# A change to a kernel

A Trainium2 kernel in Tile for eight cores. Each change is traced through the code before it is run; then its result is given, and at the end why.

## The inputs

From the reference program:

~~~python
kernel_name = 'mk_seq_postln_d1_jaxref_r8_c66989'
~~~

The reference program's inputs, by name, type and shape, before any split over the cores:

~~~text
L0_attn_x: bfloat16 [2, 1024, 128]
L0_attn_qkv_w: bfloat16 [384, 128]
L0_attn_qkv_b: bfloat16 [384]
L0_attn_out_w: bfloat16 [128, 128]
L0_attn_out_b: bfloat16 [128]
L0_ffn_ln1_weight: bfloat16 [128]
L0_ffn_ln1_bias: bfloat16 [128]
L0_ffn_ln2_weight: bfloat16 [128]
L0_ffn_ln2_bias: bfloat16 [128]
L0_ffn_qkv_weight: bfloat16 [256, 128]
L0_ffn_proj_weight: bfloat16 [128, 128]
L0_ffn_router_weight: bfloat16 [128, 8]
L0_ffn_moe_w1: bfloat16 [8, 128, 512]
L0_ffn_moe_w2: bfloat16 [8, 512, 128]
~~~

## The kernel

This version passes the check below.

~~~python
import numpy as np
import ml_dtypes
import concourse.bass as bass
import concourse.tile as tile
from concourse import mybir
from concourse.kernels.custom_comms.mesh import tile_mesh_allgather_device
F32 = mybir.dt.float32
BF16 = mybir.dt.bfloat16
ACTF = mybir.ActivationFunctionType
OP = mybir.AluOpType
AX = mybir.AxisListType
GROUPS = [list(range(8))]
EPS = 1e-5
CAP = 640.0
def input_shard_spec():
    return {}
def _slots(c):
    pair = (c & 4) | ((c & 2) ^ 2)
    quad = (c & 4) ^ 4
    return [c, c ^ 1, pair, pair + 1, quad, quad + 1, quad + 2, quad + 3]
def _tables():
    bf = ml_dtypes.bfloat16
    slopes = 0.5 ** np.arange(16, dtype=np.float64)
    idx = np.arange(128)
    eye = np.eye(128)
    upper = (idx[:, None] < idx[None, :]).astype(np.float64)
    center = eye - 1.0 / 128.0
    head = ((idx[:, None] // 8) == np.arange(16)[None, :]).astype(np.float64)
    first = np.concatenate([eye, head], axis=1).astype(bf)
    sq = np.concatenate([upper, np.ones((128, 128)), center], axis=1).astype(bf)
    dec = np.exp(-slopes[None, :, None] * np.abs(idx[:, None, None] - idx[None, None, :]))
    dec = dec.reshape(128, 2048).astype(bf)
    fq = np.stack([np.exp(-slopes[None, :] * (128 - idx[:, None])), np.exp(-slopes[None, :] * idx[:, None]), np.ones((128, 16))], axis=2)
    stat = fq.reshape(128, 48).astype(np.float32)
    per = np.zeros((8, 128, 224 + 8), np.float32)
    for c in range(8):
        f = np.zeros((128, 7, 16, 2))
        for t, j in enumerate(_slots(c)[1:]):
            if j > c:
                f[:, t, :, 0] = np.exp(-slopes[None, :] * (128 * (j - c - 1) + idx[:, None]))
            else:
                f[:, t, :, 1] = np.exp(-slopes[None, :] * (128 * (c - j) - idx[:, None]))
        per[c, :, :224] = f.reshape(128, 224)
        per[c, :, 224:232] = (np.arange(8) < c).astype(np.float32)
    return first, sq, dec, stat, per
def kernel(tc, ins, outs):
    nc = tc.nc
    out = outs[0]
    ins = {k: v[:] for k, v in ins.items()}
    x = ins["L0_attn_x"]
    first_np, sq_np, dec_np, stat_np, per_np = _tables()
    first_d = nc.inline_tensor(first_np, name="tab_first")
    sq_d = nc.inline_tensor(sq_np, name="tab_sq")
    dec_d = nc.inline_tensor(dec_np, name="tab_dec")
    stat_d = nc.inline_tensor(stat_np, name="tab_stat")
    per_d = nc.inline_tensor(per_np, name="tab_per")
    pid = nc.sync.partition_id()
    PE, ACT, DVE, POOL = (mybir.EngineType.PE, mybir.EngineType.Activation, mybir.EngineType.DVE, mybir.EngineType.Pool)
    with (
        nc.allow_non_contiguous_dma("small vectors"),
        nc.allow_low_precision("bf16 matmul operands"),
        tc.sbuf_pool(name="const", bufs=1) as cp,
        tc.sbuf_pool(name="work", bufs=2) as wp,
        tc.sbuf_pool(name="probs", bufs=4) as pp,
        tc.psum_pool(name="ps_s", bufs=2) as ps_s,
        tc.psum_pool(name="ps_a", bufs=2) as ps_a,
        tc.psum_pool(name="ps_m", bufs=2) as ps_m,
    ):
        def ct(shape, dt, name):
            return cp.tile(shape, dt, name=name)
        def wt(shape, dt, name):
            return wp.tile(shape, dt, name=name, tag=name)
        def mt(shape, dt, name):
            return ps_m.tile(shape, dt, name=name, tag="m")
        first = ct([128, 144], BF16, "first")
        nc.scalar.dma_start(out=first[:], in_=first_d[:])
        ident, head = first[:, 0:128], first[:, 128:144]
        qw_n = ct([128, 3, 128], BF16, "qw_n")
        nc.scalar.dma_start(out=qw_n[:], in_=ins["L0_attn_qkv_w"].rearrange("(a p) d -> p a d", p=128))
        qbr = ct([1, 16, 3, 8], BF16, "qbr")
        nc.scalar.dma_start(out=qbr[:].rearrange("p h e d -> p (h e d)"), in_=ins["L0_attn_qkv_b"].unsqueeze(0))
        sq = ct([128, 384], BF16, "sq")
        nc.scalar.dma_start(out=sq[:], in_=sq_d[:])
        upper, ones, center = (sq[:, i * 128:(i + 1) * 128] for i in range(3))
        c2 = (pid & 4) + 2 - (pid & 2)
        c4 = 4 - (pid & 4)
        c1 = (pid & 6) + 1 - (pid & 1)
        xo_n = [ct([128, 128], BF16, f"xo_n{b}") for b in range(2)]
        nc.sync.dma_start(out=xo_n[0][:], in_=x[0, bass.ds(pid * 128, 128), :])
        xn1 = ct([128, 2, 128], BF16, "xn1")
        nc.sync.dma_start(out=xn1[:], in_=x[:, bass.ds(c1 * 128, 128), :].rearrange("b p d -> p b d"))
        xn2 = [ct([128, 2, 128], BF16, f"xn2{b}") for b in range(2)]
        xn4 = [ct([128, 4, 128], BF16, f"xn4{b}") for b in range(2)]
        per = ct([128, 232], F32, "per")
        dec = ct([128, 2, 1024], BF16, "dec")
        for b in range(2):
            nc.sync.dma_start(out=xn2[b][:], in_=x[b, bass.ds(c2 * 128, 256), :].rearrange("(n p) d -> p n d", p=128))
            if b == 0:
                nc.sync.dma_start(out=per[:], in_=per_d[bass.ds(pid, 1)].rearrange("o p f -> (o p) f"))
                nc.sync.dma_start(out=dec[:].rearrange("p a f -> p (a f)"), in_=dec_d[:])
            nc.sync.dma_start(out=xn4[b][:], in_=x[b, bass.ds(c4 * 128, 512), :].rearrange("(n p) d -> p n d", p=128))
            if b == 0:
                nc.sync.dma_start(out=xo_n[1][:], in_=x[1, bass.ds(pid * 128, 128), :])
        stat = ct([128, 48], F32, "stat")
        nc.sync.dma_start(out=stat[:], in_=stat_d[:])
        rows = ct([4, 128], BF16, "rows")
        for r, nm in enumerate(["L0_ffn_ln1_weight", "L0_ffn_ln1_bias", "L0_ffn_ln2_weight", "L0_ffn_ln2_bias"]):
            nc.sync.dma_start(out=rows[r:r + 1, :], in_=ins[nm].unsqueeze(0))
        orow = ct([1, 128], BF16, "orow")
        nc.sync.dma_start(out=orow[:], in_=ins["L0_attn_out_b"].unsqueeze(0))
        ow_n = ct([128, 128], BF16, "ow_n")
        nc.sync.dma_start(out=ow_n[:], in_=ins["L0_attn_out_w"])
        w2_n = ct([128, 2, 128], BF16, "w2_n")
        nc.sync.dma_start(out=w2_n[:], in_=ins["L0_ffn_qkv_weight"].rearrange("(a p) d -> p a d", p=128))
        pw_n = ct([128, 128], BF16, "pw_n")
        nc.sync.dma_start(out=pw_n[:], in_=ins["L0_ffn_proj_weight"])
        rw_b = ct([128, 8], BF16, "rw_b")
        nc.sync.dma_start(out=rw_b[:], in_=ins["L0_ffn_router_weight"])
        m1 = ct([128, 8, 512], BF16, "m1")
        nc.sync.dma_start(out=m1[:], in_=ins["L0_ffn_moe_w1"].rearrange("e d f -> d e f"))
        m2 = ct([128, 8, 4, 128], BF16, "m2")
        nc.sync.dma_start(out=m2[:], in_=ins["L0_ffn_moe_w2"].rearrange("e (c p) d -> p e c d", p=128))
        fq = stat[:].rearrange("p (h s) -> p h s", s=3)
        ftab = per[:, 0:224].rearrange("p (t h s) -> p t h s", t=7, h=16)
        before = per[:, 224:232]
        xTo = [ct([128, 128], BF16, f"xTo{b}") for b in range(2)]
        xTg = [{1: ct([128, 1, 128], BF16, f"xTa{b}"), 2: ct([128, 2, 128], BF16, f"xTb{b}"), 4: ct([128, 4, 128], BF16, f"xTc{b}")} for b in range(2)]
        kTg = [{0: ct([128, 1, 128], BF16, f"kTo{b}"), 1: ct([128, 1, 128], BF16, f"kTa{b}"), 2: ct([128, 2, 128], BF16, f"kTb{b}"), 4: ct([128, 4, 128], BF16, f"kTc{b}")} for b in range(2)]
        qx = [[ct([128, 8, 128], BF16, f"qx{b}{g}") for g in range(2)] for b in range(2)]
        v0 = [ct([128, 16, 9], BF16, f"v0{b}") for b in range(2)]
        vv = [[ct([128, 16, 2, 9], BF16, f"vv{b}_{t}") for t in range(1, 8)] for b in range(2)]
        wT = ct([128, 3, 16, 8], BF16, "wT")
        wqT, wkT, wvT = (wT[:, i].rearrange("p h d -> p (h d)") for i in range(3))
        hm = ct([128, 16, 128], BF16, "hm")
        mhalf = ct([128, 1], F32, "mhalf")
        one_sq = ct([128, 128], BF16, "one_sq")
        qbp = ct([128, 3, 16, 8], BF16, "qbp")
        btm = ct([128, 128], BF16, "btm")
        fin = [ct([128, 128], BF16, f"fin{b}") for b in range(2)]
        gat = [ct([128, 8, 128], BF16, f"gat{b}") for b in range(2)]
        idf = ct([128, 128], F32, "idf")
        cenf = ct([128, 128], F32, "cenf")
        qs_ = {}
        L = {}
        acc, oo = {}, {}
        SCALE = float(1 / np.sqrt(8.0))
        def xt_of(b, k):
            return xTo[b][:].unsqueeze(1) if k == 0 else xTg[b][k][:]
        def copy(eng, dst, src):
            if eng is nc.scalar:
                nc.scalar.activation(dst, src, ACTF.Identity)
            else:
                eng.tensor_copy(dst, src)
        def load_x(b, k, eng):
            n = max(k, 1)
            src = {0: xo_n[b][:].unsqueeze(1), 1: xn1[:, b:b + 1, :], 2: xn2[b][:], 4: xn4[b][:]}[k]
            p1 = mt([128, n, 128], BF16, "ps_xt")
            for i in range(n):
                nc.tensor.transpose(p1[:, i, :], src[:, i, :], ident)
            copy(eng, xt_of(b, k), p1[:])
        def make_k(b, k, eng):
            n = max(k, 1)
            p2 = mt([128, n, 128], F32, "ps_k")
            nc.tensor.matmul(p2[:].rearrange("p n j -> p (n j)"), wkT, xt_of(b, k).rearrange("p n j -> p (n j)"), start=True, stop=True)
            copy(eng, kTg[b][k][:], p2[:])
        def make_q(b, eng):
            p3 = mt([128, 128], F32, "ps_q")
            nc.tensor.matmul(p3[:], wqT, xTo[b][:], start=True, stop=False)
            nc.tensor.matmul(p3[:], qbp[:, 0].rearrange("p h d -> p (h d)"), one_sq[:], start=False, stop=True)
            qs = qs_[b] = ct([128, 128], BF16, f"qs{b}")
            if eng is nc.scalar:
                nc.scalar.activation(qs[:], p3[:], ACTF.Identity, scale=SCALE)
            else:
                nc.vector.tensor_scalar(qs[:], p3[:], SCALE, None, op0=OP.mult)
        def make_qx(b, g, lo=0, hi=8):
            nc.vector.tensor_tensor(qx[b][g][:, lo:hi], qs_[b][:].unsqueeze(1).broadcast_to([128, hi - lo, 128]), hm[:, 8 * g + lo:8 * g + hi], op=OP.mult)
        def make_v(b, ts, eng):
            p4 = mt([128, len(ts), 16, 8], F32, "ps_v")
            for i, t in enumerate(ts):
                k = 0 if t == 0 else 1 if t == 1 else 2 if t < 4 else 4
                nc.tensor.matmul(p4[:, i].rearrange("p h d -> p (h d)"), xt_of(b, k)[:, t - k, :], wvT, start=True, stop=True)
            for i, t in enumerate(ts):
                if t == 0:
                    nc.vector.tensor_copy(v0[b][:, :, 0:8], p4[:, i])
                else:
                    eng.tensor_tensor(
                        vv[b][t - 1][:, :, :, 0:8],
                        p4[:, i].unsqueeze(2).broadcast_to([128, 16, 2, 8]),
                        ftab[:, t - 1].unsqueeze(3).broadcast_to([128, 16, 2, 8]),
                        op=OP.mult)
        def kblock(b, t):
            k = 0 if t == 0 else 1 if t == 1 else 2 if t < 4 else 4
            return kTg[b][k][:, t - k, :]
        chunks = [(0, t, g) for t in range(8) for g in range(2)] + [(1, t, g) for g in range(2) for t in range(8)]
        prob = {}
        def score(i):
            b, t, g = chunks[i]
            sp = ps_s.tile([128, 2, 512], F32, name="sp", tag="s")
            for j in range(2):
                nc.tensor.matmul(sp[:, j, :], kblock(b, t), qx[b][g][:, 4 * j:4 * j + 4, :].rearrange("p s n -> p (s n)"), start=True, stop=True)
            pr = prob[i] = pp.tile([128, 8, 128], BF16, name="pr", tag="pr")
            nc.scalar.activation(pr[:].rearrange("p h n -> p (h n)"), sp[:].rearrange("p r n -> p (r n)"), ACTF.Exp)
        def decay(i):
            b, t, g = chunks[i]
            pd = wt([128, 8, 128], BF16, "pd")
            nc.vector.tensor_mul(pd[:].rearrange("p h n -> p (h n)"), prob[i][:].rearrange("p h n -> p (h n)"), dec[:, g, :])
            prob[i] = pd
        def apply_v(i):
            b, t, g = chunks[i]
            pr = prob.pop(i)
            fresh = b not in acc
            if fresh:
                acc[b] = ps_a.tile([128, 16, 27], F32, name=f"acc{b}", tag="a")
            for hh in range(8):
                h = 8 * g + hh
                if t == 0:
                    nc.tensor.matmul(acc[b][:, h, 18:27], pr[:, hh, :], v0[b][:, h, :], start=(fresh and hh == 0), stop=False, skip_group_check=True)
                else:
                    nc.tensor.matmul(acc[b][:, h, 0:18], pr[:, hh, :], vv[b][t - 1][:, h].rearrange("p s d -> p (s d)"), start=(fresh and hh == 0), stop=(t == 7), skip_group_check=True)
        def finish_attn(b, h0, n):
            a = acc[b][:, h0:h0 + n]
            if b not in oo:
                oo[b] = ct([128, 16, 8], BF16, f"o{b}")
            t1 = wt([128, n, 3, 9], F32, f"t1_{n}")
            nc.vector.tensor_tensor(t1[:], a.rearrange("p h (s d) -> p h s d", s=3),
                                    fq[:, h0:h0 + n].unsqueeze(3).broadcast_to([128, n, 3, 9]), op=OP.mult)
            t2 = wt([128, n, 9], F32, f"t2_{n}")
            nc.vector.tensor_reduce(t2[:], t1[:].rearrange("p h s d -> p h d s"), axis=AX.X, op=OP.add)
            rc = wt([128, n, 1], F32, f"rc_{n}")
            nc.vector.reciprocal(rc[:], t2[:, :, 8:9])
            nc.vector.tensor_tensor(oo[b][:, h0:h0 + n, :], t2[:, :, 0:8], rc[:].broadcast_to([128, n, 8]), op=OP.mult)
        def late1():
            psr = mt([128, 8], BF16, "ps_rows")
            nc.tensor.transpose(psr[:, 0:4], rows[:], ident[0:4, 0:4])
            cols = ct([128, 4], F32, "cols")
            nc.vector.tensor_copy(cols[:], psr[:, 0:4])
            L["l1w"], L["l1b"], L["l2w"], L["l2b"] = (cols[:, i:i + 1] for i in range(4))
        def late_bv():
            bvp = mt([128, 1], F32, "ps_bv")
            nc.tensor.matmul(bvp[:], qbp[:, 2].rearrange("p h d -> p (h d)"), one_sq[:, 0:1], start=True, stop=True)
            bvb = L["bvb"] = ct([128, 1], BF16, "bvb")
            nc.vector.tensor_copy(bvb[:], bvp[:])
        def late2():
            p = mt([128, 4, 128], BF16, "ps_lw")
            for i, w in enumerate([ow_n[:], pw_n[:], w2_n[:, 0, :], w2_n[:, 1, :]]):
                nc.tensor.transpose(p[:, i, :], w, ident)
            lw = L["lw"] = ct([128, 4, 128], BF16, "lw")
            nc.vector.tensor_copy(lw[:], p[:])
            L["woT"] = lw[:, 0, :]
            wp = L["wpT"] = ct([128, 128], BF16, "wpTh")
            nc.gpsimd.tensor_scalar(wp[:], lw[:, 1, :], 0.5, None, op0=OP.mult)
        def scale_weights():
            w2T = L["w2T"] = L["lw"][:, 2:4, :].rearrange("p a c -> p (a c)")
            w2s = L["w2s"] = ct([128, 256], BF16, "w2s")
            nc.vector.tensor_scalar(w2s[:], w2T, L["l1w"], None, op0=OP.mult)
            bb = L["bb"] = ct([128, 128], BF16, "bb")
            nc.gpsimd.tensor_copy(bb[:], L["l1b"].broadcast_to([128, 128]))
            rwf = L["rwf"] = ct([128, 8], F32, "rwf")
            nc.gpsimd.tensor_copy(rwf[:], rw_b[:])
            rws = L["rws"] = ct([128, 8], F32, "rws")
            nc.vector.tensor_scalar(rws[:], rw_b[:], L["l2w"], None, op0=OP.mult)
            lbb = L["lbb"] = ct([128, 128], F32, "lbb")
            nc.gpsimd.tensor_copy(lbb[:], L["l2b"].broadcast_to([128, 128]))
        def late3():
            bb, w2T, w2s = L["bb"], L["w2T"], L["w2s"]
            pb = mt([128, 256], F32, "ps_b")
            nc.tensor.matmul(pb[:], bb[:], w2T, start=True, stop=True)
            b2 = L["b2"] = ct([128, 8, 4, 8], F32, "b2")
            nc.vector.tensor_copy(b2[:].rearrange("p g e d -> p (g e d)"), pb[:])
            pc = mt([128, 256], F32, "ps_c")
            nc.tensor.matmul(pc[:], center, w2s[:], start=True, stop=True)
            w2c = L["w2c"] = ct([128, 256], BF16, "w2c")
            nc.vector.tensor_copy(w2c[:], pc[:])
        def late4():
            pt = mt([1, 128], F32, "ps_t")
            nc.tensor.matmul(pt[:], L["bvb"][:], L["woT"], start=True, stop=True)
            nc.vector.tensor_tensor(btm[0:1, :], pt[:], orow[:], op=OP.add)
            rwf, rws, lbb = L["rwf"], L["rws"], L["lbb"]
            pr = mt([128, 2, 8], F32, "ps_rw")
            nc.tensor.matmul(pr[:, 0, :], cenf[:], rws[:], start=True, stop=True)
            nc.tensor.matmul(pr[:, 1, :], lbb[:], rwf[:], start=True, stop=True)
            rwc = ct([128, 2, 8], F32, "rwc")
            nc.vector.tensor_copy(rwc[:], pr[:])
            L["rwc"], L["lb"] = rwc[:, 0, :], rwc[:, 1, :]
        def var_of(src, name):
            st = wt([128, 6], F32, "st")
            nc.vector.bn_stats(st[:], src)
            mv = wt([128, 2], F32, "mv" + name)
            return st, mv
        def rsqrt(mv, name, a, c):
            ve = wt([128, 1], F32, "ve" + name)
            nc.vector.tensor_scalar(ve[:], mv[:, 1:2], a, c, op0=OP.mult, op1=OP.add)
            rs = wt([128, 1], F32, "rs" + name)
            nc.gpsimd.tensor_tensor(rs[:], ve[:], mhalf[:], op=OP.pow)
            return rs
        S_ = {0: {}, 1: {}}
        def pre_y(b):
            pyy = mt([128, 2, 128], F32, "ps_y")
            xo = xTo[b][:]
            nc.tensor.matmul(pyy[:, 0, :], xo, ident, start=True, stop=False, skip_group_check=True)
            nc.tensor.matmul(pyy[:, 0, :], one_sq[:], btm[:], start=False, stop=False, skip_group_check=True)
            nc.tensor.matmul(pyy[:, 1, :], ident, xo, start=False, stop=False, skip_group_check=True)
            nc.tensor.matmul(pyy[:, 1, :], btm[:], one_sq[:], start=False, stop=False, skip_group_check=True)
            S_[b]["py"] = pyy
        def post_attn(b):
            S = S_[b]
            late_act = nc.scalar if b == 1 else nc.vector
            p = mt([128, 128], BF16, "ps_oT")
            nc.tensor.transpose(p[:], oo[b][:].rearrange("p h d -> p (h d)"), ident)
            oT = wt([128, 128], BF16, "oT")
            nc.vector.tensor_copy(oT[:], p[:])
            yield
            pyy = S["py"]
            nc.tensor.matmul(pyy[:, 0, :], oT[:], L["woT"], start=False, stop=False, skip_group_check=True)
            nc.tensor.matmul(pyy[:, 1, :], L["woT"], oT[:], start=False, stop=True, skip_group_check=True)
            py, pyT = pyy[:, 0, :], pyy[:, 1, :]
            st, mv = var_of(py, "a")
            yT = wt([128, 128], BF16, "yT")
            nc.vector.tensor_copy(yT[:], pyT)
            nc.vector.bn_aggr(mv[:], st[:])
            rs1 = rsqrt(mv, "n", 1.0 + EPS, EPS * EPS)
            rs0 = rsqrt(mv, "a", 1.0, EPS)
            yield
            pq = mt([128, 256], F32, "ps_q2")
            nc.tensor.matmul(pq[:], yT[:], L["w2c"][:], start=True, stop=True)
            yield
            q2 = ct([128, 8, 4, 8], F32, f"q2_{b}")
            bias = L["b2"] if b == 0 else S_[0]["b2"]
            nc.vector.scalar_tensor_tensor(q2[:].rearrange("p g e d -> p (g e d)"), pq[:], rs1[:], bias[:].rearrange("p g e d -> p (g e d)"), op0=OP.mult, op1=OP.add)
            o2 = wt([128, 8, 2, 8], BF16, "o2")
            x1 = S["x1"] = ct([128, 128], F32, f"x1_{b}")
            if b == 0:
                nc.vector.tensor_scalar(o2[:], q2[:, :, 3:4, :].broadcast_to([128, 8, 2, 8]), 2.0, None, op0=OP.mult)
                nc.vector.tensor_scalar(x1[:], py, mv[:, 0:1], rs0[:], op0=OP.subtract, op1=OP.mult)
                v02 = S["v02"] = ct([128, 8, 1, 8], F32, "v02")
                nc.gpsimd.tensor_scalar(v02[:], q2[:, :, 3:4, :], 2.0, None, op0=OP.mult)
                b21 = S["b2"] = ct([128, 8, 4, 8], F32, "b21")
                nc.gpsimd.tensor_copy(b21[:, :, 0:2, :], L["b2"][:, :, 0:2, :])
                nc.gpsimd.tensor_tensor(b21[:, :, 2:4, :], L["b2"][:, :, 2:4, :], q2[:, :, 2:4, :], op=OP.subtract)
            else:
                pr2 = wt([128, 8, 2, 8], F32, "pr2")
                nc.vector.tensor_tensor(pr2[:], q2[:, :, 0:2, :], q2[:, :, 2:3, :].broadcast_to([128, 8, 2, 8]), op=OP.mult)
                vm = wt([128, 8, 1, 8], F32, "vm")
                nc.gpsimd.tensor_tensor(vm[:], q2[:, :, 3:4, :], S_[0]["v02"][:], op=OP.add)
                d = wt([128, 8, 2], F32, "d")
                nc.vector.tensor_reduce(d[:], pr2[:], axis=AX.X, op=OP.add)
                th = wt([128, 8, 2], F32, "th")
                nc.scalar.activation(th[:], d[:], ACTF.Tanh, scale=float(0.5 / np.sqrt(8.0)))
                nc.vector.tensor_scalar(x1[:], py, mv[:, 0:1], rs0[:], op0=OP.subtract, op1=OP.mult)
                yield
                tm = wt([128, 8, 2, 8], F32, "tm")
                nc.vector.tensor_tensor(tm[:], q2[:, :, 3:4, :].broadcast_to([128, 8, 2, 8]), th[:].unsqueeze(3).broadcast_to([128, 8, 2, 8]), op=OP.mult)
                nc.vector.tensor_tensor(o2[:], tm[:], vm[:].broadcast_to([128, 8, 2, 8]), op=OP.add)
            yield
            ph = mt([128, 2, 128], F32, "ps_h")
            nc.tensor.matmul(ph[:, 0, :], idf[:], x1[:], start=True, stop=False, skip_group_check=True)
            if b == 0:
                yield
            nc.tensor.matmul(ph[:, 1, :], x1[:], idf[:], start=False, stop=False, skip_group_check=True)
            p = mt([128, 128], BF16, "ps_o2T")
            nc.tensor.transpose(p[:], o2[:].rearrange("p g j d -> p (g j d)"), ident)
            o2T = wt([128, 128], BF16, "o2T")
            nc.vector.tensor_copy(o2T[:], p[:])
            yield
            nc.tensor.matmul(ph[:, 0, :], o2T[:], L["wpT"][:], start=False, stop=False, skip_group_check=True)
            nc.tensor.matmul(ph[:, 1, :], L["wpT"][:], o2T[:], start=False, stop=True, skip_group_check=True)
            hh, hhT = ph[:, 0, :], ph[:, 1, :]
            st, mv = var_of(hh, "b")
            nc.vector.bn_aggr(mv[:], st[:])
            rs = rsqrt(mv, "b", 1.0, EPS)
            hT = wt([128, 128], F32, "hT")
            copy(late_act, hT[:], hhT)
            yield
            base = S["base"] = ct([128, 128], F32, f"base_{b}")
            z = wt([128, 128], BF16, "z")
            pl = mt([128, 8], F32, "ps_l")
            nc.tensor.matmul(pl[:], hT[:], L["rwc"], start=True, stop=True)
            nc.vector.tensor_scalar(z[:], hh, mv[:, 0:1], rs[:], op0=OP.subtract, op1=OP.mult)
            if b == 0:
                nc.vector.tensor_add(base[:], hh, x1[:])
            yield
            p = mt([128, 128], BF16, "ps_zT") if b == 0 else ps_s.tile([128, 128], BF16, name="ps_zT1", tag="s")
            nc.tensor.transpose(p[:], z[:], ident)
            lg = ct([128, 8], F32, f"lg{b}")
            nc.vector.scalar_tensor_tensor(lg[:], pl[:], rs[:], L["lb"], op0=OP.mult, op1=OP.add)
            mx = wt([128, 8], F32, "mx")
            nc.vector.max(mx[:], lg[:])
            x2 = S["x2"] = ct([128, 128], BF16, f"x2_{b}")
            if b == 1:
                nc.scalar.activation(x2[:], p[:], ACTF.Identity, scale=L["l2w"], bias=L["l2b"])
            selb = wt([128, 8], BF16, "selb")
            nc.vector.tensor_scalar(selb[:], lg[:], mx[:, 1:2], None, op0=OP.is_ge)
            if b == 0:
                nc.vector.tensor_scalar(x2[:], p[:], L["l2w"], L["l2b"], op0=OP.mult, op1=OP.add)
            yield
            pc = mt([128, 2, 8], F32, "ps_cnt")
            nc.tensor.matmul(pc[:, 1, :], ones, selb[:], start=True, stop=True)
            nc.tensor.matmul(pc[:, 0, :], upper, selb[:], start=True, stop=True)
            cnt = ct([128, 8], BF16, f"cnt_{b}")
            nc.vector.tensor_copy(cnt[:], pc[:, 1, :])
            pos = ct([128, 8], F32, f"pos_{b}")
            nc.vector.tensor_copy(pos[:], pc[:, 0, :])
            ng = ct([128, 1], F32, f"ng{b}")
            nc.vector.tensor_scalar(ng[:], mx[:, 0:1], mx[:, 1:2], -0.5, op0=OP.add, op1=OP.mult)
            if b == 1:
                nc.vector.tensor_add(base[:], hh, x1[:])
            tw = ct([128, 8], F32, f"tw{b}")
            S["lg"], S["ng"] = lg, ng
            every = ct([128, 8, 8], BF16, f"every_{b}")
            tile_mesh_allgather_device(tc, every[:], cnt[:], "R p f -> S p R f", replica_groups=GROUPS)
            S["pos"], S["every"], S["tw"], S["selb"] = pos, every, tw, selb
            yield
        def gate_tanh(b):
            nc.scalar.activation(S_[b]["tw"][:], S_[b]["lg"][:], ACTF.Tanh, bias=S_[b]["ng"][:])
        def gates(b):
            S = S_[b]
            w = S["w"] = ct([128, 8], F32, f"w_{b}")
            nc.vector.tensor_scalar(w[:], S["tw"][:], 0.5, 0.5, op0=OP.mult, op1=OP.add)
            nc.vector.tensor_mul(w[:], w[:], S["selb"][:])
        def weights(b):
            S = S_[b]
            tmp = wt([128, 8, 8], F32, "rtmp")
            nc.vector.tensor_tensor(tmp[:], S["every"][:].rearrange("p r e -> p e r"), before.unsqueeze(1).broadcast_to([128, 8, 8]), op=OP.mult)
            r0 = wt([128, 8], F32, "r0")
            nc.vector.tensor_reduce(r0[:], tmp[:], axis=AX.X, op=OP.add)
            if b == 0:
                r1 = wt([128, 8], F32, "r1")
                nc.vector.tensor_reduce(r1[:], S["every"][:].rearrange("p r e -> p e r"), axis=AX.X, op=OP.add)
                lim = S["lim"] = ct([128, 8], F32, "lim")
                nc.vector.tensor_scalar(lim[:], r1[:], -1.0, CAP - 0.5, op0=OP.mult, op1=OP.add)
            else:
                lim = S_[0]["lim"]
            S["r0"], S["lim"] = r0, lim
        def weights2(b):
            S = S_[b]
            r0, lim = S["r0"], S["lim"]
            pf = wt([128, 8], F32, "pf")
            nc.vector.tensor_add(pf[:], S["pos"][:], r0[:])
            kp = wt([128, 8], F32, "kp")
            if b == 0:
                nc.vector.tensor_scalar(kp[:], pf[:], CAP, None, op0=OP.is_lt)
            else:
                nc.vector.tensor_tensor(kp[:], pf[:], lim[:], op=OP.is_lt)
            wk = S["wk"] = ct([128, 8], F32, f"wk_{b}")
            nc.vector.tensor_mul(wk[:], kp[:], S["w"][:])
        hid, up = {}, {}
        def gemm1(b, e2):
            g = ps_s.tile([128, 2, 4, 128], F32, name="g", tag="s")
            for j in range(2):
                for c in range(4):
                    nc.tensor.matmul(g[:, j, c, :], m1[:, 2 * e2 + j, 128 * c:128 * c + 128], S_[b]["x2"][:], start=True, stop=True)
            ac = hid[b, e2] = pp.tile([128, 2, 4, 128], BF16, name="ac", tag="ac")
            nc.scalar.activation(ac[:].rearrange("p j c n -> p (j c n)"), g[:].rearrange("p j c n -> p (j c n)"), ACTF.Gelu)
        def gemm2(b, e2):
            if (b, e2) == (1, 3):
                up[b, e2] = mt([128, 2, 128], F32, "ps_e1")[:]
            elif (b, e2) == (1, 2):
                up[b, e2] = ps_a.tile([128, 2, 128], F32, name="ps_e", tag="a")[:]
            elif e2 % 2 == 0:
                p = ps_a.tile([128, 4, 128], F32, name="ps_e", tag="a")
                up[b, e2], up[b, e2 + 1] = p[:, 0:2, :], p[:, 2:4, :]
            p = up[b, e2]
            for j in range(2):
                for c in range(4):
                    nc.tensor.matmul(p[:, j, :], hid[b, e2][:, j, c, :], m2[:, 2 * e2 + j, c, :], start=(c == 0), stop=(c == 3))
        def combine(b, e):
            S = S_[b]
            if e == 0:
                S["am"] = ct([128, 128], F32, f"am_{b}")
            prev = S["base"] if e == 0 else S["am"]
            nc.vector.scalar_tensor_tensor(S["am"][:], up[b, e // 2][:, e % 2, :], S["wk"][:, e:e + 1], prev[:], op0=OP.mult, op1=OP.add)
        def final_stats(b):
            am = S_[b]["am"]
            st, mv = var_of(am[:], "c")
            nc.vector.bn_aggr(mv[:], st[:])
            S_[b]["mv"], S_[b]["rs"] = mv, rsqrt(mv, "c", 1.0, EPS)
        def final_out(b):
            S = S_[b]
            nc.vector.tensor_scalar(fin[b][:], S["am"][:], S["mv"][:, 0:1], S["rs"][:], op0=OP.subtract, op1=OP.mult)
            tile_mesh_allgather_device(tc, gat[b][:], fin[b][:], "R (a n) d -> S (R a) n d", {"n": 8}, replica_groups=GROUPS)
            nc.sync.dma_start(out=out[b].rearrange("(p n) d -> p n d", n=8), in_=gat[b][:])
        def keep_warm(n):
            w = ps_s.tile([128, 512], F32, name="wps", tag="s")
            for _ in range(n):
                nc.tensor.matmul(w[:], warm[:, 0:128], warm[:], start=True, stop=True)
        with tc.manual_schedule(engines={PE, ACT, DVE, POOL}):
            warm = ct([128, 512], BF16, "warm")
            nc.vector.memset(warm[:], 0.0)
            nc.vector.memset(qbp[:], 0.0)
            nc.vector.memset(btm[:], 0.0)
            nc.gpsimd.memset(one_sq[:], 1.0)
            nc.gpsimd.memset(mhalf[:], -0.5)
            keep_warm(7)
            nc.vector.tensor_copy(hm[:, 0:8], head[:, 0:8].unsqueeze(2).broadcast_to([128, 8, 128]))
            nc.vector.tensor_copy(qbp[0:1], qbr[:].rearrange("p h e d -> p e h d"))
            nc.gpsimd.tensor_copy(hm[:, 8:16], head[:, 8:16].unsqueeze(2).broadcast_to([128, 8, 128]))
            ps = mt([128, 3, 128], BF16, "ps_qw")
            for a in range(3):
                nc.tensor.transpose(ps[:, a, :], qw_n[:, a, :], ident)
            nc.vector.tensor_copy(wT[:], ps[:].rearrange("p a c -> p (a c)").rearrange("p (h e d) -> p e h d", e=3, d=8))
            for b in range(2):
                nc.gpsimd.memset(v0[b][:, :, 8:9], 1.0)
            for b in range(2):
                for t in range(1, 8):
                    nc.gpsimd.tensor_copy(vv[b][t - 1][:, :, :, 8:9], ftab[:, t - 1].unsqueeze(3))
            nc.gpsimd.tensor_copy(idf[:], ident)
            nc.gpsimd.tensor_copy(cenf[:], center)
            load_x(0, 0, nc.scalar)
            make_q(0, nc.scalar)
            make_k(0, 0, nc.scalar)
            make_qx(0, 0, 0, 4)
            make_qx(0, 0, 4, 8)
            load_x(0, 1, nc.scalar)
            score(0)
            make_qx(0, 1)
            make_k(0, 1, nc.vector)
            chain0 = post_attn(0)
            stages = {
                0: lambda: (make_v(0, [0], nc.vector), load_x(0, 2, nc.vector)),
                1: lambda: (make_k(0, 2, nc.vector), make_v(0, [1], nc.vector), decay(0)),
                2: lambda: (load_x(0, 4, nc.vector), decay(1)),
                3: lambda: make_v(0, [2, 3], nc.vector),
                4: lambda: make_k(0, 4, nc.vector),
                5: lambda: make_v(0, [4, 5], nc.vector),
                6: lambda: make_v(0, [6, 7], nc.vector),
                7: lambda: load_x(1, 0, nc.vector),
                8: lambda: (make_k(1, 0, nc.vector), make_q(1, nc.vector)),
                9: lambda: (load_x(1, 1, nc.vector), load_x(1, 2, nc.vector), make_qx(1, 0)),
                10: lambda: (make_v(1, [0], nc.vector), make_k(1, 1, nc.vector)),
                11: lambda: (make_k(1, 2, nc.vector), late1(), make_qx(1, 1)),
                12: lambda: (load_x(1, 4, nc.vector), make_v(1, [1], nc.vector)),
                13: lambda: (make_v(1, [2, 3], nc.vector), late_bv()),
                14: lambda: make_k(1, 4, nc.vector),
                15: lambda: (late2(), make_v(1, [4, 5], nc.vector)),
                16: lambda: (make_v(1, [6, 7], nc.vector), scale_weights()),
                17: lambda: (decay(16), finish_attn(0, 0, 16)),
                18: lambda: late3(),
                19: lambda: late4(),
                20: lambda: (next(chain0), pre_y(0)),
                21: lambda: next(chain0),
                22: lambda: next(chain0),
                23: lambda: next(chain0),
                24: lambda: next(chain0),
                25: lambda: (decay(24), next(chain0)),
                26: lambda: next(chain0),
                28: lambda: next(chain0),
                29: lambda: (finish_attn(1, 0, 8), next(chain0)),
                30: lambda: (next(chain0), pre_y(1)),
            }
            ready = {}
            for i in range(32):
                ready.setdefault(i + (4 if i < 2 else 2 if chunks[i][1] == 0 else 1), []).append(i)
            for i in range(32):
                if i + 1 < 32:
                    score(i + 1)
                for j in ready.get(i, []):
                    apply_v(j)
                if i in stages:
                    stages[i]()
            apply_v(31)
            finish_attn(1, 8, 8)
            gemm1(0, 0)
            gate_tanh(0)
            gemm1(0, 1)
            chain1 = post_attn(1)
            next(chain1)
            gates(0)
            next(chain1)
            gemm1(0, 2)
            gemm2(0, 0)
            weights(0)
            next(chain1)
            gemm1(0, 3)
            gemm2(0, 1)
            next(chain1)
            next(chain1)
            gemm2(0, 2)
            gemm2(0, 3)
            next(chain1)
            weights2(0)
            next(chain1)
            keep_warm(3)
            combine(0, 0)
            combine(0, 1)
            next(chain1)
            keep_warm(1)
            next(chain1)
            combine(0, 2)
            next(chain1)
            gemm1(1, 0)
            gemm1(1, 1)
            gate_tanh(1)
            gemm1(1, 2)
            gemm1(1, 3)
            for e2 in range(4):
                gemm2(1, e2)
            for e in range(3, 8):
                combine(0, e)
            gates(1)
            weights(1)
            weights2(1)
            final_stats(0)
            combine(1, 0)
            combine(1, 1)
            final_out(0)
            for e in range(2, 8):
                combine(1, e)
            final_stats(1)
            final_out(1)
~~~

## The check

Each version is built for the chip and then run in the instruction-level simulator with its race detector on. The run must end, and the outputs must be finite and agree with the reference within bounds. A version can fail by a data race, a semaphore race, a deadlock, NaN or inf, wrong values, a read of memory that it has not written, or a refusal by the build. The simulator fills memory that was never written with NaN and refuses most reads of bytes that still belong to an earlier tile. Tile gives a tile its slot at its first write; tiles of one tag take their slots in the order in which the code first writes them, while other ready work may be reordered; a deadlock over slots is found when the kernel is built.

## Change 1, to the kernel above

~~~diff
--- before.py
+++ after.py
@@ -179,6 +179,10 @@
             for i, t in enumerate(ts):
                 k = 0 if t == 0 else 1 if t == 1 else 2 if t < 4 else 4
                 nc.tensor.matmul(p4[:, i].rearrange("p h d -> p (h d)"), xt_of(b, k)[:, t - k, :], wvT, start=True, stop=True)
+            if eng is nc.gpsimd:
+                vf = wt([128, 2, 16, 8], F32, "vf")
+                nc.vector.tensor_copy(vf[:, 0:len(ts)], p4[:])
+                p4 = vf
             for i, t in enumerate(ts):
                 if t == 0:
                     nc.vector.tensor_copy(v0[b][:, :, 0:8], p4[:, i])
@@ -221,11 +225,16 @@
             a = acc[b][:, h0:h0 + n]
             if b not in oo:
                 oo[b] = ct([128, 16, 8], BF16, f"o{b}")
-            t1 = wt([128, n, 3, 9], F32, f"t1_{n}")
-            nc.vector.tensor_tensor(t1[:], a.rearrange("p h (s d) -> p h s d", s=3),
-                                    fq[:, h0:h0 + n].unsqueeze(3).broadcast_to([128, n, 3, 9]), op=OP.mult)
+            k = 2 if n == 16 else 3
+            t1 = wt([128, n, k, 9], F32, f"t1_{n}")
+            nc.vector.tensor_tensor(t1[:], a[:, :, 0:9 * k].rearrange("p h (s d) -> p h s d", s=k),
+                                    fq[:, h0:h0 + n, 0:k].unsqueeze(3).broadcast_to([128, n, k, 9]), op=OP.mult)
             t2 = wt([128, n, 9], F32, f"t2_{n}")
-            nc.vector.tensor_reduce(t2[:], t1[:].rearrange("p h s d -> p h d s"), axis=AX.X, op=OP.add)
+            if n == 16:
+                nc.vector.tensor_add(t2[:], t1[:, :, 0, :], a[:, :, 18:27])
+                nc.vector.tensor_add(t2[:], t2[:], t1[:, :, 1, :])
+            else:
+                nc.vector.tensor_reduce(t2[:], t1[:].rearrange("p h s d -> p h d s"), axis=AX.X, op=OP.add)
             rc = wt([128, n, 1], F32, f"rc_{n}")
             nc.vector.reciprocal(rc[:], t2[:, :, 8:9])
             nc.vector.tensor_tensor(oo[b][:, h0:h0 + n, :], t2[:, :, 0:8], rc[:].broadcast_to([128, n, 8]), op=OP.mult)
@@ -392,6 +401,9 @@
             nc.vector.tensor_scalar(selb[:], lg[:], mx[:, 1:2], None, op0=OP.is_ge)
             if b == 0:
                 nc.vector.tensor_scalar(x2[:], p[:], L["l2w"], L["l2b"], op0=OP.mult, op1=OP.add)
+            ng = ct([128, 1], F32, f"ng{b}")
+            nc.vector.tensor_scalar(ng[:], mx[:, 0:1], mx[:, 1:2], -0.5, op0=OP.add, op1=OP.mult)
+            S["lg"], S["ng"] = lg, ng
             yield
             pc = mt([128, 2, 8], F32, "ps_cnt")
             nc.tensor.matmul(pc[:, 1, :], ones, selb[:], start=True, stop=True)
@@ -400,18 +412,15 @@
             nc.vector.tensor_copy(cnt[:], pc[:, 1, :])
             pos = ct([128, 8], F32, f"pos_{b}")
             nc.vector.tensor_copy(pos[:], pc[:, 0, :])
-            ng = ct([128, 1], F32, f"ng{b}")
-            nc.vector.tensor_scalar(ng[:], mx[:, 0:1], mx[:, 1:2], -0.5, op0=OP.add, op1=OP.mult)
             if b == 1:
                 nc.vector.tensor_add(base[:], hh, x1[:])
-            tw = ct([128, 8], F32, f"tw{b}")
-            S["lg"], S["ng"] = lg, ng
             every = ct([128, 8, 8], BF16, f"every_{b}")
             tile_mesh_allgather_device(tc, every[:], cnt[:], "R p f -> S p R f", replica_groups=GROUPS)
-            S["pos"], S["every"], S["tw"], S["selb"] = pos, every, tw, selb
+            S["pos"], S["every"], S["selb"] = pos, every, selb
             yield
         def gate_tanh(b):
-            nc.scalar.activation(S_[b]["tw"][:], S_[b]["lg"][:], ACTF.Tanh, bias=S_[b]["ng"][:])
+            tw = S_[b]["tw"] = ct([128, 8], F32, f"tw{b}")
+            nc.scalar.activation(tw[:], S_[b]["lg"][:], ACTF.Tanh, bias=S_[b]["ng"][:])
         def gates(b):
             S = S_[b]
             w = S["w"] = ct([128, 8], F32, f"w_{b}")
@@ -466,9 +475,16 @@
         def combine(b, e):
             S = S_[b]
             if e == 0:
-                S["am"] = ct([128, 128], F32, f"am_{b}")
-            prev = S["base"] if e == 0 else S["am"]
-            nc.vector.scalar_tensor_tensor(S["am"][:], up[b, e // 2][:, e % 2, :], S["wk"][:, e:e + 1], prev[:], op0=OP.mult, op1=OP.add)
+                S["am"], S["an"] = ct([128, 128], F32, f"am_{b}"), ct([128, 128], F32, f"an_{b}")
+            src, w = up[b, e // 2][:, e % 2, :], S["wk"][:, e:e + 1]
+            if e == 1:
+                nc.vector.tensor_scalar(S["an"][:], src, w, None, op0=OP.mult)
+                return
+            dst = S["an"] if e in (3, 5) else S["am"]
+            prev = S["base"] if e == 0 else dst
+            nc.vector.scalar_tensor_tensor(dst[:], src, w, prev[:], op0=OP.mult, op1=OP.add)
+            if e == 5:
+                nc.vector.tensor_add(S["am"][:], S["am"][:], S["an"][:])
         def final_stats(b):
             am = S_[b]["am"]
             st, mv = var_of(am[:], "c")
@@ -490,7 +506,7 @@
             nc.vector.memset(btm[:], 0.0)
             nc.gpsimd.memset(one_sq[:], 1.0)
             nc.gpsimd.memset(mhalf[:], -0.5)
-            keep_warm(7)
+            keep_warm(6)
             nc.vector.tensor_copy(hm[:, 0:8], head[:, 0:8].unsqueeze(2).broadcast_to([128, 8, 128]))
             nc.vector.tensor_copy(qbp[0:1], qbr[:].rearrange("p h e d -> p e h d"))
             nc.gpsimd.tensor_copy(hm[:, 8:16], head[:, 8:16].unsqueeze(2).broadcast_to([128, 8, 128]))
@@ -515,6 +531,7 @@
             make_qx(0, 1)
             make_k(0, 1, nc.vector)
             chain0 = post_attn(0)
+            V1 = nc.vector
             stages = {
                 0: lambda: (make_v(0, [0], nc.vector), load_x(0, 2, nc.vector)),
                 1: lambda: (make_k(0, 2, nc.vector), make_v(0, [1], nc.vector), decay(0)),
@@ -523,33 +540,33 @@
                 4: lambda: make_k(0, 4, nc.vector),
                 5: lambda: make_v(0, [4, 5], nc.vector),
                 6: lambda: make_v(0, [6, 7], nc.vector),
-                7: lambda: load_x(1, 0, nc.vector),
+                7: lambda: (load_x(1, 0, nc.vector), late1()),
                 8: lambda: (make_k(1, 0, nc.vector), make_q(1, nc.vector)),
                 9: lambda: (load_x(1, 1, nc.vector), load_x(1, 2, nc.vector), make_qx(1, 0)),
                 10: lambda: (make_v(1, [0], nc.vector), make_k(1, 1, nc.vector)),
-                11: lambda: (make_k(1, 2, nc.vector), late1(), make_qx(1, 1)),
-                12: lambda: (load_x(1, 4, nc.vector), make_v(1, [1], nc.vector)),
-                13: lambda: (make_v(1, [2, 3], nc.vector), late_bv()),
+                11: lambda: (make_k(1, 2, nc.vector), late_bv(), make_qx(1, 1)),
+                12: lambda: (late2(), load_x(1, 4, nc.vector)),
+                13: lambda: (make_v(1, [1], V1), scale_weights()),
                 14: lambda: make_k(1, 4, nc.vector),
-                15: lambda: (late2(), make_v(1, [4, 5], nc.vector)),
-                16: lambda: (make_v(1, [6, 7], nc.vector), scale_weights()),
-                17: lambda: (decay(16), finish_attn(0, 0, 16)),
-                18: lambda: late3(),
-                19: lambda: late4(),
-                20: lambda: (next(chain0), pre_y(0)),
+                15: lambda: late3(),
+                16: lambda: (late4(), make_v(1, [2, 3], V1)),
+                17: lambda: (finish_attn(0, 0, 16), decay(16)),
+                18: lambda: make_v(1, [4, 5], V1),
+                19: lambda: (next(chain0), pre_y(0)),
+                20: lambda: (next(chain0), make_v(1, [6, 7], V1)),
                 21: lambda: next(chain0),
                 22: lambda: next(chain0),
                 23: lambda: next(chain0),
                 24: lambda: next(chain0),
-                25: lambda: (decay(24), next(chain0)),
-                26: lambda: next(chain0),
-                28: lambda: next(chain0),
-                29: lambda: (finish_attn(1, 0, 8), next(chain0)),
-                30: lambda: (next(chain0), pre_y(1)),
+                25: lambda: (next(chain0), decay(24)),
+                27: lambda: next(chain0),
+                28: lambda: (next(chain0), finish_attn(1, 0, 8)),
+                29: lambda: next(chain0),
+                30: lambda: pre_y(1),
             }
             ready = {}
             for i in range(32):
-                ready.setdefault(i + (4 if i < 2 else 2 if chunks[i][1] == 0 else 1), []).append(i)
+                ready.setdefault(i + (4 if chunks[i][1] == 0 else 1), []).append(i)
             for i in range(32):
                 if i + 1 < 32:
                     score(i + 1)
@@ -564,34 +581,31 @@
             gemm1(0, 1)
             chain1 = post_attn(1)
             next(chain1)
+            gemm1(0, 2)
             gates(0)
             next(chain1)
-            gemm1(0, 2)
+            weights(0)
+            next(chain1)
+            gemm1(0, 3)
             gemm2(0, 0)
-            weights(0)
-            next(chain1)
-            gemm1(0, 3)
+            next(chain1)
+            next(chain1)
             gemm2(0, 1)
-            next(chain1)
-            next(chain1)
             gemm2(0, 2)
+            next(chain1)
+            weights2(0)
+            next(chain1)
             gemm2(0, 3)
-            next(chain1)
-            weights2(0)
-            next(chain1)
-            keep_warm(3)
             combine(0, 0)
             combine(0, 1)
             next(chain1)
             keep_warm(1)
             next(chain1)
+            gate_tanh(1)
             combine(0, 2)
             next(chain1)
-            gemm1(1, 0)
-            gemm1(1, 1)
-            gate_tanh(1)
-            gemm1(1, 2)
-            gemm1(1, 3)
+            for e2 in range(4):
+                gemm1(1, e2)
             for e2 in range(4):
                 gemm2(1, e2)
             for e in range(3, 8):
@@ -599,11 +613,11 @@
             gates(1)
             weights(1)
             weights2(1)
+            for e in range(6):
+                combine(1, e)
             final_stats(0)
-            combine(1, 0)
-            combine(1, 1)
-            final_out(0)
-            for e in range(2, 8):
+            for e in range(6, 8):
                 combine(1, e)
             final_stats(1)
+            final_out(0)
             final_out(1)
~~~

### Trace

1. The hunks in order.
 - `make_v`: a branch for `eng is nc.gpsimd` that copies PSUM `p4` to SBUF `vf`.
 - `finish_attn`: for n == 16, two factors are multiplied and columns 18:27 are added straight from `acc`.
 - `post_attn`: `ng`, `S["lg"]` and `S["ng"]` move one yield earlier. `tw` is now made in `gate_tanh`.
 - `combine`: two partial sums, `am` and a new `an`.
 - `keep_warm(7)` becomes 6, and `V1 = nc.vector` is added.
 - `stages` is rescheduled (late1 to late4, `make_v(1, ...)`, chain0).
 - `ready`: every t == 0 chunk now waits 4 trips.
 - Tail: chain1 is interleaved differently with gemm1 and gemm2. `keep_warm(3)` goes, `gate_tanh(1)` comes earlier, and the final stages are reordered.

2. `make_v`. Could GpSimd be given PSUM? Every call passes `nc.vector` or `V1`, and `V1 = nc.vector`. The branch never runs and `vf` is never allocated.

3. `finish_attn(0, 0, 16)`. `a` is [128,16,27] with column order s=0 (0:9), s=1 (9:18), own block (18:27). With k = 2, `a[:, :, 0:18]` splits into [128,16,2,9], and `fq[:, 0:16, 0:2]` broadcasts to the same shape. The third table of `fq` is `np.ones`, so adding `a[:, :, 18:27]` unscaled gives the same sum. The first add has one PSUM input (`a`) and one SBUF input (`t1`), which respects the limit of one PSUM tensor input to a VectorE instruction that the Trainium skill's PSUM page states. The second add works in place on `t2` with equal access patterns. For n = 8, k = 3 and the old computation is unchanged.

4. `ready`. For b = 0: i=0→4, 1→5, 2→3, as before. For b = 1: i=16→20, 17→18, 18→19, 23→24; 24→28, 25→26, 31→32 (the explicit `apply_v(31)`). Now chunk 17 opens `acc[1]` instead of 16. Does that break accumulation? `fresh` is then true at t = 1, so `start` falls on head 0 columns 0:18 and clears the bits of the whole bank. The later first writes, such as chunk 16's 18:27 and the g = 1 heads, carry no start and find clear bits, so they overwrite. No second start occurs, since `b not in acc` is false by then. This is the first idiom in the skill's PSUM page. `acc` is 16*27*4 = 1728 bytes, inside one bank.

5. Probabilities. `decay(16)` runs at trip 17 and its `pd` is used at 20; `decay(24)` runs at 25 and is used at 28. `pd` has two slots: tiles 0 and 1 are consumed at trips 4 and 5, before 17. `pr` has four slots: score(20) at trip 19 needs pr 16, whose reader decay(16) is at 17. score(28) at 27 needs pr 24, read at 25. Other chunks are applied one trip after their index, so no cycle forms.

6. Are b = 1 operands made before use? `vv` t=1 at stage 13, used at trip 18; t=2,3 at 16, used at 19 and 20; t=4,5 at 18, used at 21 and 22; t=6,7 at 20, used at 23 and 24. `kT` k=4: loaded at 12, made at 14, first scored (chunk 20) at trip 19. `qx[1][1]` at 11, first scored at trip 23. All precede.

7. The late functions. late1 (7) fills `l1w`..`l2b`; late_bv (11) gives `bvb`; late2 (12) gives `lw`, `woT`, `wpT`; scale_weights (13) uses `lw`, `l1w`, `l2w`; late3 (15) uses `bb`, `w2T`, `w2s`; late4 (16) uses `bvb`, `woT`, `rws`, `lbb` and writes `btm`. pre_y(0) at 19 reads `btm`. Every dictionary key exists at trace time.

8. chain0 has ten yields for b = 0. The calls are 19 to 25 (seven), then 27, 28, 29: ten. No StopIteration. `finish_attn(0)` at 17 precedes the first; chunk 15 was applied at 16.

9. Tag "m" has two slots. Can three tiles be live? At 19, `ps_oT` is consumed by its copy, then `ps_y` opens. At 20, `ps_y` plus `ps_v`, which is consumed inside `make_v`. At 21, `ps_y` plus `ps_q2`; at 22, `q2` and `x1` end both. At 23, `ps_h`; at 24, plus `ps_o2T`, consumed there. At 27, `ps_h` plus `ps_l`; `z` and `base` end `ps_h`. At 28, `ps_l` plus `ps_zT`, both ended. At 29, `ps_cnt`, ended. At 30, `ps_y` for b = 1. At most two are live, so no slot waits on later work.

10. chain1: the tail calls come after chain1 is made (1), gates(0) (2), weights(0) (3), gemm2(0,0) (4, 5), gemm2(0,2) (6), weights2(0) (7), combine(0,1) (8), keep_warm (9), combine(0,2) (10). Ten yields for b = 1 as well. Its "m" tiles: `ps_y`+`ps_oT`, `ps_y`+`ps_q2`, `ps_h`+`ps_o2T`, `ps_h`+`ps_l`, then `ps_h`+`ps_cnt`, with `base` reading `hh` in the last segment. `ps_e1` follows those readers.

11. Tag "s": gemm1 tiles are read by Gelu, the warm tile has no reader, and `ps_zT1` is read by x2 on ScalarE in the same segment. Tag "ac" has four slots: gemm1(1,0) needs hid(0,0), read by gemm2(0,0) earlier. Tag "a": gemm2(0,0) needs a slot freed by finish_attn. gemm2(1,0) needs combine(0,3), and gemm2(1,2) needs combine(0,7). Those combines are written later on VectorE. Do they wait on that PE work? combine(0,3..7) read only b = 0 tiles, `wk_0`, `am` and `an`, and VectorE work before them needs only PE work up to chain1's end. No cycle.

12. `gate_tanh(1)` after call 9: `lg` and `ng` are written in segment 9, and `S["lg"]`, `S["ng"]` are set there. `tw` is created and written in `gate_tanh`, and `gates(b)` follows in both cases. weights(0) stays between calls 2 and 3 of chain1, so its wait on the gather keeps its place on VectorE.

13. `combine`: e=0 am = base + w0·u0; e=1 writes an fully; e=2 am; e=3 an; e=4 am; e=5 an, then am += an; e=6, 7 am. All eight terms are counted once. The order for b = 1 is 0..5 then 6, 7; for b = 0 it is 0, 1, 2, 3..7. `an` is never read before e=1. Names `an_0`, `an_1` add 1 KiB per partition, while `t1_16` shrinks.

14. `final_out(0)` now comes after final_stats(1). Is `mvc` of b = 0 still held? `mvc`, `vec` and `rsc` have two slots each and exactly two tiles, so both stay live. The gathers keep the order 0 then 1 on every core. The body of `tile_mesh_allgather_device` is not printed, but its calls and operands are unchanged.

15. Weighing: no step left a fault. The riskiest new access is chunk 17 opening `acc[1]` before chunk 16. The single `start=(fresh and hh == 0)` closes it, since every other first write overwrites on clear bits. A pass is expected, with some residual doubt over slot scheduling in the reordered tail.

Verdict before the run: it passes the check (chance of passing: 91 in 100).

### Result

The version passed the check.

## Why change 1 passed

A near version deadlocked:

~~~text
concourse.bass_interp.DeadlockException: Deadlock detected!
Tile ps_v_728 (needed by I-729, InstMatmult from kernel.py::181) is waiting for a slot of tag 'm' of pool 'ps_m' (bufs=2); all of that tag's slots are held by ps_q2_726, ps_y_671.
If the tiles on a line above must be live at the same time, raise bufs= for their tag or give some of them another tag.
Core 0, ins I-730, InstMatmult from kernel.py::181 deadlocked waiting for instruction I-729, InstMatmult from kernel.py::181 to start in instruction I-730
Core 0, ins I-731, InstTensorTensor from kernel.py::190 deadlocked waiting for instruction I-730, InstMatmult from kernel.py::181 to complete in instruction I-731
[cut]
~~~

From that version to this one:

~~~diff
--- before.py
+++ after.py
@@ -554,6 +554,6 @@
                 18: lambda: make_v(1, [4, 5], V1),
                 19: lambda: (next(chain0), pre_y(0)),
-                20: lambda: next(chain0),
-                21: lambda: (next(chain0), make_v(1, [6, 7], V1)),
+                20: lambda: (next(chain0), make_v(1, [6, 7], V1)),
+                21: lambda: next(chain0),
                 22: lambda: next(chain0),
                 23: lambda: next(chain0),
~~~

The tightest place is tag `m`, `tc.psum_pool(name="ps_m", bufs=2)`, between trips 19 and 22. `pre_y(0)` opens `ps_y` at 19. `py` stays needed until `nc.vector.tensor_scalar(x1[:], py, ...)` at 22, so one slot remains for everything else.

At 20 the passing stage is `(next(chain0), make_v(1, [6, 7], V1))`. That `next` allocates no `m` tile, so `ps_v` takes the second slot, and its last reader is inside `make_v`. At 21 `ps_q2` reuses the slot, and at 22 `q2` and `x1` release both.

The near version put `make_v` after trip 21's `next`, which had just opened `ps_q2` and yielded before `q2` read it. The message says this: `ps_v_728`, needed by I-729, waits on tag 'm', "held by ps_q2_726, ps_y_671". I-731, InstTensorTensor, waits for I-730, which waits for I-729. The releasing reads, `q2` and `x1` at trip 22, are written after I-731 on VectorE, which `tc.manual_schedule` lists, so they stand behind it; the printed lines do not name them. The rule comes from the message: a tile's first write waits until a slot of its tag is free.

On a chip. No chip run of this version is shown, and a pass in the simulator leaves that open.

The trace in hindsight. The forecast was right. Step 9 decided it: "At 20, `ps_y` plus `ps_v`, which is consumed inside `make_v`", then "At 21, `ps_y` plus `ps_q2`; at 22, `q2` and `x1` end both". That is exactly the window the near version breaks. The ten yields, the apply trips 20, 18 and 28, and the operand trips all recount. Step 15 named chunk 17 opening `acc[1]` as the riskiest access; it is sound, but the `m` window was the closer one. The pass settles the doubt about slot scheduling in the reordered tail. Step 14 leaned on the unprinted body of `tile_mesh_allgather_device`.

To carry over. When a helper that opens a PSUM tile is moved between steps of a generator under a manual schedule, list the tiles of that tag still unread at each yield and compare with `bufs`. A tile whose last reader stands after the yield on the same engine as the helper's own reader leaves no way out when the slots are full.
